# A change to a kernel

A Trainium2 kernel in raw Bass. Each change is traced through the code before it is run; then its result is given, and at the end why.

## The inputs

From the reference program:

~~~python
kernel_name = 'mk_cond_seq_d2_seqx_r4_5d115a'
~~~

The reference program's inputs, by name, type and shape:

~~~text
x: float32 [8, 256, 256]
cond_1024: float32 [8, 256]
fside_BxSx3_0: float32 [8, 256, 3]
L0_cond_norm1_w: float32 [256]
L0_cond_qkv_w: float32 [768, 256]
L0_cond_q_norm_w: float32 [16]
L0_cond_k_norm_w: float32 [16]
L0_cond_proj_w: float32 [256, 256]
L0_cond_proj_b: float32 [256]
L0_cond_norm2_w: float32 [256]
L0_cond_w1: float32 [682, 256]
L0_cond_w3: float32 [682, 256]
L0_cond_w2: float32 [256, 682]
L0_cond_ada_w: float32 [1536, 256]
L0_cond_ada_b: float32 [1536]
L1_cond_W_mod: float32 [256, 1536]
L1_cond_b_mod: float32 [1536]
L1_cond_W_qkv: float32 [256, 3072]
L1_cond_W_out: float32 [1024, 256]
L1_cond_b_out: float32 [256]
L1_cond_W1: float32 [256, 1024]
L1_cond_b1: float32 [1024]
L1_cond_W2: float32 [1024, 256]
L1_cond_b2: float32 [256]
~~~

## The kernel

This version passes the check below. Parts that the changes do not touch are left out, as marked.

~~~python
from contextlib import ExitStack
import math
import numpy as np
import concourse.bass as bass
from concourse import mybir
F32 = mybir.dt.float32
F32R = mybir.dt.float32r
ALU = mybir.AluOpType
ACT = mybir.ActivationFunctionType
AX = mybir.AxisListType
P = 128
NB = 8
PASSES = 2 * NB
NTOK = 256
TT = NTOK // P
D = 256
FT = D // P
HEADS = 16
UNITS = HEADS // 2
# ... lines 20 to 24 left out
SCALE = [16 ** -0.5, 64 ** -0.5]
NMOD = 6 * D
BANKS = 6
RING = 12
class Count:
    def __init__(self, sem, *per):
        self.sem, self.per = sem, per if len(per) == 2 else per * 2
    def at(self, n, k):
        first = min(n, NB) * self.per[0] + max(n - NB, 0) * self.per[1]
        return max(first + k, 0)
def bcast(ap, axis, n):
    a = ap.unsqueeze(axis)
    shape = list(a.shape)
    shape[axis] = n
    return a.to_broadcast(shape)
def passes(n):
    return [n] if 0 <= n < PASSES else []
def first(n):
# ... lines 43 to 48 stand in the diff
    x_src = ins["x"].rearrange("b (t p) d -> b p t d", p=P)
    y_dst = out.rearrange("b (t p) d -> b p t d", p=P)
    gates = [nc.dram_tensor(f"gates{L}", [NB, 4 * D], F32, kind="Internal").ap() for L in range(2)]
    ctx = ExitStack()
    with ctx:
        def sb(name, shape, dt=F32):
            return ctx.enter_context(nc.sbuf_tensor(name, shape, dt))
# ... lines 56 to 59 left out
        def count(name, *per):
            return Count(sem(name), *per)
# ... lines 62 to 68 left out
        X = sb("X", [P, NB, TT, D])
        pt = sb("pt", [P, RING, 512])
        qk = sb("qk", [P, 8, 2, NTOK])
# ... lines 72 to 76 left out
        vf = area[:, :].rearrange("p (s t c) -> p s t c", s=2, t=TT)
        vz = sb("vz", [P, 2, TT, HEADS, 32])
        m2 = sb("m2", [P, 2, HEADS, 12])
        hact = sb("hact", [P, 8, NTOK])
        h = sb("h", [P, 2, FT, NTOK])
# ... lines 82 to 91 stand in the diff
        dg = sb("dg", [P, TT, D])
# ... lines 93 to 101 stand in the diff
        rinv = sb("rinv", [P, NTOK])
        hss = sb("hss", [P, TT, 32])
# ... lines 104 to 114 left out
        idsum = sb("idsum", [P, 32])
# ... lines 116 to 123 left out
        V, R = ps("V"), ps("R")
# ... lines 125 to 129 left out
        s_ident, s_zero, s_half, s_sums, s_sel, s_hot = (sem(x) for x in ("s_ident", "s_zero", "s_half", "s_sums", "s_sel", "s_hot"))
# ... lines 131 to 133 left out
        g1_in, g2_in = count("g1_in", 16), count("g2_in", 16)
        stored = sem("stored")
        st1, st2 = count("st1", 3, 2), count("st2", 3, 2)
        ms1, rs1, xn_ok, h_ok = count("ms1", 1), count("rs1", 1), count("xn_ok", 1), count("h_ok", 2)
# ... lines 138 to 149 stand in the diff
        turns, turn_of = [], {}
        def free_at(what, n, *i):
            if what == "mod":
                return mod_add, 4 * n + i[0] + 1
# ... lines 154 to 164 stand in the diff
                c, k = ((sw_ok, a_ok)[i[0] % 2], i[0] // 2 + 1) if n < NB else (a_ok, i[0] + 1)
            elif i:
                c, k = dict(qT=qka, nm=nm_ok, rb=ot_ok, qk=qraw_ok)[what], i[0] + 1
            else:
                c, k = dict(pj=(pjg_ok, 1), dn=(dng_ok, 1), xnT=(h_ok, 2), h2T=(h2_ok, 2))[what]
            return c.sem, c.at(n, k)
        def claim(pe, *name):
            i = len(turns)
            if i >= BANKS:
                free, value = free_at(*turns[i - BANKS])
                pe.wait_ge(free, value)
            turns.append(name)
            turn_of[name] = i
            return T[i % BANKS], t_full[i % BANKS]
        def filled(eng, *name):
            i = turn_of[name]
            eng.wait_ge(t_full[i % BANKS], i // BANKS + 1)
            return T[i % BANKS]
# ... lines 183 to 195 stand in the diff
            mm, tr = nc.tensor.matmul, nc.tensor.transpose
            def modulation(L):
                pe.wait_ge(c_act, L + 1)
                src = (cT, cact)[L]
                for q in range(4):
                    pe.wait_ge(mod_in[L][q // 2], 16)
                    bank, full = claim(pe, "mod", L, q)
                    for k in range(FT):
                        ins = mm(bank[0:NB, 0:384], src[:, k, :], wmod[L][:, k, 384 * q:384 * q + 384], start=(k == 0), stop=(k == FT - 1))
                    ins.then_inc(full, 1)
            def modulation_T(L):
                pe.wait_ge(mod_row, L + 1)
                bank, full = claim(pe, "modT", L)
                for j, c in enumerate([256, 384, 0, 128, 1024, 1152, 768, 896]):
                    ins = tr(bank[:, 8 * j:8 * j + 8], modr[:, c:c + P], ident[0:NB, 0:NB])
                ins.then_inc(full, 1)
            def turned(name, n, src, ok):
                pe.wait_ge(ok.sem, ok.at(n, 1))
                bank, full = claim(pe, name, n)
# ... lines 215 to 218 left out
                ins.then_inc(full, 1)
            def q_and_k(n, t):
                pe.wait_ge(wqkv_in[0], 16)
                pe.wait_ge(h_ok.sem, h_ok.at(n, 2))
                bank, full = claim(pe, "qk", n, t)
                for k in range(FT):
                    ins = mm(bank[:, :], h[:, n % 2, k, t * P:(t + 1) * P], wqkv[0][:, k, 0:512], start=(k == 0), stop=(k == FT - 1))
                ins.then_inc(full, 1)
            def stack_T(n, i):
                pe.wait_ge(st_ok.sem, st_ok.at(n, 2))
                bank, full = claim(pe, "qT", n, i)
# ... lines 230 to 233 left out
                ins.then_inc(full, 1)
            def unit_qk(n, u):
                pe.wait_ge(wqkv_in[1], 16)
                pe.wait_ge(h_ok.sem, h_ok.at(n, 2))
                bank, full = claim(pe, "q1", n, u)
                for q in range(2):
                    c = q * 1024 + u * P
# ... lines 241 to 246 stand in the diff
                if n < NB:
                    for t in range(TT):
                        for k in range(FT):
                            ins = mm(bank[:, t * D:(t + 1) * D], h[:, n % 2, k, t * P:(t + 1) * P], wqkv[0][:, k, 512:768], start=(k == 0), stop=(k == FT - 1))
                else:
                    t, c = i % 2, 2048 + 512 * (i // 2)
# ... lines 253 to 268 stand in the diff
            def maxima_T(n, half):
                pe.wait_ge(max_ok.sem, max_ok.at(n, 8 * half + 8))
                bank, full = claim(pe, "nm", n, half)
# ... lines 272 to 288 stand in the diff
            def weigh_first(n, g):
                pe.wait_ge(v_ok.sem, v_ok.at(n, 2))
                pe.wait_ge(ex_ok.sem, ex_ok.at(n, 8 * g + 8))
                pe.wait_ge(o_ok.sem, o_ok.at(n, g))
                if g == 0:
                    pe.wait_ge(rc_ok.sem, rc_ok.at(n, 0))
                for hh in range(2):
                    for kt in range(TT):
                        for q in range(4):
                            hd = 8 * g + 2 * q + hh
                            mm(V[32 * q:32 * q + 32, 0:NTOK], vz[:, n % 2, kt, hd, :], prob(n, hd)[:, kt * NTOK:(kt + 1) * NTOK],
                               start=(hh + kt == 0), stop=(hh + kt == 2))
                for hh in range(2):
                    for kt in range(TT):
                        for q in range(4):
                            ins = mm(R[32 * q:32 * q + 32, 0:NTOK], oh0[:, 2 * g + hh, :], prob(n, 8 * g + 2 * q + hh)[:, kt * NTOK:(kt + 1) * NTOK],
                                     start=(g + hh + kt == 0), stop=(g + hh + kt == 3))
# ... lines 306 to 339 stand in the diff
                        ins = mm(bank[:, t * D:(t + 1) * D], osb[:, o_tile(n, k), t * P:(t + 1) * P], wo[L][:, k, :], start=(k == 0), stop=(k == KO[L] - 1))
                ins.then_inc(full, 1)
            def hidden(n, i):
                L = n // NB
                pe.wait_ge(ffn_in[L], 16 * (3 - L))
                pe.wait_ge(h2_ok.sem, h2_ok.at(n, 2))
                bank, full = claim(pe, "hid", n, i)
# ... lines 347 to 351 left out
                ins.then_inc(full, 1)
            def down(n):
                L = n // NB
                pe.wait_ge(a_ok.sem, a_ok.at(n, a_ok.per[L]))
                bank, full = claim(pe, "dn", n)
                for t in range(TT):
                    for k in range(HID[L]):
                        ins = mm(bank[:, t * D:(t + 1) * D], hact[:, k, t * P:(t + 1) * P], w2[L][:, k, :], start=(k == 0), stop=(k == HID[L] - 1))
                ins.then_inc(full, 1)
            pe.wait_ge(s_ident, 2)
# ... lines 362 to 401 stand in the diff
                    if u == 2:
# ... lines 403 to 419 stand in the diff
                            modulation_T(1)
                    if u == 4:
                        for m in first(n):
                            weigh_first(m, 0)
                        for m in first(f):
                            q_and_k(m, 0)
                            q_and_k(m, 1)
                    if u == 5:
# ... lines 428 to 434 stand in the diff
                            hidden(m, 1)
                        for m in second(b):
                            for i in range(4):
                                hidden(m, i)
                    if u == 7:
# ... lines 440 to 445 stand in the diff
            for L in range(2):
                sp.dma_start(bmod[L], ins[("ada_b", "b_mod")[L]].partition_broadcast(NB)).then_inc(const_in, 16)
# ... lines 448 to 450 left out
                if L == 0:
# ... lines 452 to 458 left out
                    sp.dma_start(X[:, 0, :, :], x_src[0]).then_inc(x_in[0], 16)
                    sp.dma_start(wqkv[0][:, :, :], ins["qkvT0"].rearrange("p (k n) -> p k n", k=FT)).then_inc(wqkv_in[0], 16)
                    sp.dma_start(X[:, 1, :, :], x_src[1]).then_inc(x_in[1], 16)
# ... lines 462 to 466 left out
            for s in range(2, NB):
                sp.dma_start(X[:, s, :, :], x_src[s]).then_inc(x_in[s], 16)
# ... lines 469 to 477 left out
            for n in range(1, PASSES + 2):
                for m in passes(n - 1):
                    sp.wait_ge(dng_ok.sem, dng_ok.at(m, 0))
                    sp.wait_ge(x2b_ok.sem, x2b_ok.at(m, 0))
                    L = m // NB
# ... lines 483 to 486 left out
                for m in second(n - 2):
                    sp.wait_ge(y_ok.sem, y_ok.at(m, 1))
                    sp.dma_start(y_dst[m - NB], X[:, m - NB, :, :]).then_inc(stored, 16)
# ... lines 490 to 495 left out
        def _(pool):
            g = nc.gpsimd
            g.memset(ident[:, :], 0.0).then_inc(s_ident, 1)
# ... lines 499 to 504 left out
            g.memset(vz[:, :, :, :, :], 0.0).then_inc(s_zero, 1)
# ... lines 506 to 512 left out
            def gated_bias(n):
# ... lines 514 to 518 left out
                g.tensor_tensor(X[:, n % NB, :, :], X[:, n % NB, :, :], bcast(g1[:, 0, :], 1, TT), ALU.add).then_inc(xr_ok.sem, 1)
            def add_projected(n):
                pool.wait_ge(xr_ok.sem, xr_ok.at(n, 1))
                pool.wait_ge(pjg_ok.sem, pjg_ok.at(n, 1))
                g.tensor_tensor(X[:, n % NB, :, :], X[:, n % NB, :, :], pg[:, :, :], ALU.add).then_inc(x2_ok.sem, 1)
            def gated_bias2(n):
# ... lines 525 to 527 left out
                g.tensor_tensor(X[:, n % NB, :, :], X[:, n % NB, :, :], bcast(g2[:, 1, :], 1, TT), ALU.add).then_inc(x2b_ok.sem, 1)
            def add_down(n):
# ... lines 530 to 535 left out
                g.tensor_tensor(X[:, n % NB, :, :], X[:, n % NB, :, :], dg[:, :, :], ALU.add).then_inc(y_ok.sem, 1)
            def cos_part(n, t):
# ... lines 538 to 542 left out
                g.tensor_tensor(o4, i4, bcast(cs[:, TT * n + t, 0, :, :], 2, HEADS), ALU.mult).then_inc(m1_ok.sem, 1)
            def head_norm(n, t):
# ... lines 545 to 563 stand in the diff
                    if u == 2:
                        for m in passes(d):
                            add_down(m)
                    if u == 4:
                        for m in passes(b):
# ... lines 569 to 581 left out
        def _(act):
            a = nc.scalar
            act.wait_ge(trig_red, 1)
# ... lines 585 to 597 stand in the diff
                for ft in range(FT):
                    a.activation(dst[:, ft, :], bank[:, ft * NTOK:(ft + 1) * NTOK], ACT.Identity,
                                 bias=ab[:, n // NB, j + 2 + ft, n % NB:n % NB + 1], scale=ab[:, n // NB, j + ft, n % NB:n % NB + 1]).then_inc(ok.sem, 1)
            def raw_heads(n, t):
                bank = filled(act, "qk", n, t)
                act.wait_ge(hss_ok.sem, hss_ok.at(n, t))
                act.wait_ge(a_ok.sem, a_ok.at(n - 4, 2))
                a.activation(sq[:, :], bank[:, :], ACT.Square, scale=0.25).then_inc(sq_ok.sem, 1)
                act.wait_ge(qf_ok.sem, qf_ok.at(n - 1, t + 1))
                a.copy(qraw[:, t, :], bank[:, :]).then_inc(qraw_ok.sem, 1)
            def heads_T(n, i):
                bank = filled(act, "qT", n, i)
# ... lines 610 to 616 stand in the diff
                    act.wait_ge(s_zero, 3)
                    for hh in range(2):
                        for t in range(TT):
                            ins = a.copy(vz[:, n % 2, t, :, :].rearrange("p (u h) c -> p u h c", h=2)[:, :, hh, 16 * hh:16 * hh + 16],
                                         bank[:, t * D:(t + 1) * D].rearrange("p (u h c) -> p u h c", h=2, c=16)[:, :, hh, :])
                        ins.then_inc(v_ok.sem, 1)
                else:
                    a.copy(vf[:, n % 2, i % 2, 512 * (i // 2):512 * (i // 2) + 512], bank[:, :]).then_inc(v_ok.sem, 1)
            def keep_maxima(n, half):
                bank = filled(act, "nm", n, half)
                a.copy(nmT[:, half, :], bank[:, 0:NTOK]).then_inc(nm_ok.sem, 1)
            def exps(n, u):
                if (n, u) == (0, 0):
# ... lines 630 to 643 stand in the diff
                for j in range(2):
                    ins = a.activation(hact[:, 2 * i + j, :], bank[:, j * NTOK:(j + 1) * NTOK], ACT.Gelu, bias=b1c[:, 2 * i + j:2 * i + j + 1])
                ins.then_inc(a_ok.sem, 1)
# ... lines 647 to 669 stand in the diff
                    if u == 1:
                        for m in first(e):
                            heads_T(m, 0)
                            heads_T(m, 1)
                    if u == 2:
# ... lines 675 to 689 stand in the diff
                            keep_weighed(m, 0)
                        for m in first(f):
                            raw_heads(m, 0)
                            raw_heads(m, 1)
                    if u == 5:
# ... lines 695 to 701 stand in the diff
                    if u == 7:
                        for m in first(b):
# ... lines 704 to 706 left out
        def _(dve):
# ... lines 708 to 721 left out
            sa, ca, kt = ang[:, 1, :, :], ang[:, 0, :, :], kk[:, 0, :, :]
            step(v.tensor_scalar(kt, sa, 1 / (2 * math.pi), magic, ALU.mult, ALU.add))
            step(v.tensor_scalar(kt, kt, magic, None, ALU.subtract))
            for c in (c1, c2, c3):
                step(v.scalar_tensor_tensor(out=sa, in0=kt, scalar=-c, in1=sa, op0=ALU.mult, op1=ALU.add))
            pi = 3.1415925
            step(v.tensor_scalar(sa, sa, pi, -pi, ALU.min, ALU.max))
            step(v.tensor_scalar(ca, sa, math.pi / 2, None, ALU.add))
            step(v.tensor_scalar(kt, ca, pi, -2 * math.pi, ALU.is_gt, ALU.mult))
# ... lines 731 to 747 stand in the diff
            v.tensor_scalar(cact[:, :, :], cact[:, :, :], 0.5, None, ALU.mult).then_inc(c_act, 2)
            def tables():
                dve.wait_ge(trig_sin, 1)
                step(v.tensor_scalar(kk[:, 1, :, :], trig[:, 1, :, :], -1.0, None, ALU.mult))
# ... lines 752 to 759 left out
            def modulation(L):
                for q in range(4):
                    bank = filled(dve, "mod", L, q)
                    v.tensor_tensor(modr[:, 384 * q:384 * q + 384], bank[0:NB, 0:384], bmod[L][:, 384 * q:384 * q + 384], ALU.add).then_inc(mod_add, 1)
# ... lines 764 to 770 left out
            def modulation_T(L):
                bank = filled(dve, "modT", L)
                for j in range(8):
                    src, to = bank[:, 8 * j:8 * j + 8], ab[:, L, j, :]
# ... lines 775 to 782 left out
            def norm_stats(n, src, st, ag, ms, st_ok_, ms_ok):
                L = n // NB
# ... lines 785 to 793 left out
                if L == 0:
                    v.tensor_tensor(ms, ag[:, :, 0], ag[:, :, 0], ALU.mult).then_inc(st_ok_.sem, 1)
                    dve.wait_ge(st_ok_.sem, st_ok_.at(n, 3))
                    v.scalar_tensor_tensor(out=ms, in0=ms, scalar=EPS[0], in1=ag[:, :, 1], op0=ALU.add, op1=ALU.add).then_inc(ms_ok.sem, 1)
                else:
                    v.tensor_scalar(ms, ag[:, :, 1], EPS[1], None, ALU.add).then_inc(ms_ok.sem, 1)
# ... lines 800 to 816 left out
            def norm2_stats(n):
                dve.wait_ge(x2_ok.sem, x2_ok.at(n, 1))
                norm_stats(n, X[:, n % NB, :, :], stat2, aggr2, msq2[:, :], st2, ms2)
            def norm2(n):
                dve.wait_ge(rs2.sem, rs2.at(n, 1))
                dve.wait_ge(h2_ok.sem, h2_ok.at(n, 0))
                normed(n, xn2, X[:, n % NB, :, :], aggr2, rstd2, xn2_ok)
            def maxima(n, u):
# ... lines 825 to 838 stand in the diff
                v.tensor_reduce(hss[:, t, :], sq[:, :].rearrange("p (h d) -> p h d", d=16), AX.X, ALU.add).then_inc(hss_ok.sem, 1)
            def sin_part(n, t):
# ... lines 841 to 848 left out
            def rotate(n, t):
# ... lines 850 to 852 left out
                v.tensor_tensor(f3, f3, m2[:, :, :, :].rearrange("p q h d -> p (q h) d"), ALU.add).then_inc(qf_ok.sem, 1)
            def scale_heads(n, t):
                dve.wait_ge(qf_ok.sem, qf_ok.at(n, t + 1))
                dve.wait_ge(hr_ok.sem, hr_ok.at(n, t + 1))
                dve.wait_ge(qka.sem, qka.at(n, 0))
# ... lines 858 to 864 stand in the diff
                dve.wait_ge(o_ok.sem, o_ok.at(n, 2 * j + 2))
                to = osb[:, o_tile(n, 2 * j):o_tile(n, 2 * j) + 2, :].rearrange("p a b -> p (a b)")
                v.tensor_tensor(to, to, bank[:, :], ALU.mult).then_inc(ot_ok.sem, 1)
            def gate_projected(n):
                bank = filled(dve, "pj", n)
                dve.wait_ge(x2_ok.sem, x2_ok.at(n, 0))
                dve.wait_ge(g1_in.sem, g1_in.at(n, 16))
                v.tensor_tensor(pg[:, :, :], bank[:, :].rearrange("p (t d) -> p t d", t=TT), bcast(g1[:, 1, :], 1, TT), ALU.mult).then_inc(pjg_ok.sem, 1)
            def gate_down(n):
                bank = filled(dve, "dn", n)
                dve.wait_ge(y_ok.sem, y_ok.at(n, 0))
                dve.wait_ge(g2_in.sem, g2_in.at(n, 16))
                v.tensor_tensor(dg[:, :, :], bank[:, :].rearrange("p (t d) -> p t d", t=TT), bcast(g2[:, 0, :], 1, TT), ALU.mult).then_inc(dng_ok.sem, 1)
# ... lines 878 to 884 stand in the diff
                v.scalar_tensor_tensor(out=hact[:, 2 * p:2 * p + 2, :].rearrange("p a b -> p (a b)"), in0=bank[:, :], scalar=0.5, in1=t1[:, p % 2, :],
                                       op0=ALU.mult, op1=ALU.mult).then_inc(a_ok.sem, 1)
            dve.wait_ge(s_half, 1)
            dve.wait_ge(const_in, 16 * 8)
            modulation(0)
# ... lines 890 to 926 stand in the diff
                    if u == 3:
                        for m in passes(b):
# ... lines 929 to 987 left out
    arrays, ins = {}, {}
# ... lines 989 to 991 left out
        ins[name] = nc.dram_tensor(f"in_{name}", a.shape, _mybir.dt.from_np(a.dtype), kind="ExternalInput").ap()
# ... lines 993 to 996 left out
~~~

## The check

Each version is built for the chip and then run in the instruction-level simulator with its race detector on. The run must end, and the outputs must be finite and agree with the reference within bounds. A version can fail by a data race, a semaphore race, a deadlock, NaN or inf, wrong values, a read of memory that it has not written, or a refusal by the build. The simulator fills memory that was never written with NaN and refuses most reads of bytes that still belong to an earlier tile. The race detector takes semaphore waits and drains, with what follows from them, as order. Queue order serves between TensorE's matmuls and transposes, except in the row-tile case below; on another engine it does not order a compute instruction's write after an earlier compute instruction's read, whatever the distance. It also counts as data races, when nothing orders them, two engines on one PSUM bank and 32-partition quadrant, reads included; two matmuls from different row tiles of one tiling mode into one bank and quadrant; and two Pool instructions in which different Q7 cores both read or both write the same 16 partitions, the cores being counted from each operand's start partition. A wait on an engine's compute instruction covers its earlier compute instructions. Most reads of SBUF or PSUM bytes last written under another tensor's name are refused, padding included.

## Change 1, to the kernel above

~~~diff
--- before.py
+++ after.py
@@ -43,6 +43,8 @@
     return [n] if 0 <= n < NB else []
 def second(n):
     return [n] if NB <= n < PASSES else []
+def coming(n):
+    return first(n + 2) + second(n + 1)
 def unit_at(n, v):
     return [(m, v % UNITS) for m in passes(n + v // UNITS)]
 def build(nc, ins, out):
@@ -82,10 +84,10 @@
         h2 = sb("h2", [P, FT, NTOK])
         xn = sb("xn", [P, TT, D])
         xn2 = sb("xn2", [P, TT, D])
-        th = sb("th", [P, 2, 512])
+        th = sb("th", [P, 512])
+        qk1 = sb("qk1", [P, 2, 2, 2, NTOK], F32R)
         t1 = sb("t1", [P, 2, 512])
         sq = t1[:, 1, :]
-        pair = vz[:, 0, :, :, :].rearrange("p t h c -> p (t h c)").rearrange("p (s c) -> p s c", s=4)
         g1 = sb("g1", [P, 2, D])
         g2 = sb("g2", [P, 2, D])
         pg = sb("pg", [P, TT, D])
@@ -93,9 +95,9 @@
         cs = sb("cs", [P, NB * TT, 2, 2, 16])
         ident = sb("ident", [P, P])
         sel0 = sb("sel0", [P, 4, P], F32R)
-        sel1 = sb("sel1", [P, UNITS, P], F32R)
         oh0 = sb("oh0", [P, 4, 32])
-        oh1 = sb("oh1", [P, UNITS, 64])
+        negm, negb = sb("negm", [P, 2, TT]), sb("negb", [P, 2, 2, TT])
+        rsum, rinv1 = sb("rsum", [P, 2, 2, TT]), sb("rinv1", [P, 2, 2, TT])
         rb0 = sb("rb0", [P, 2, P])
         nm = sb("nm", [P, 2, TT, P])
         nmT = sb("nmT", [P, 2, NTOK], F32R)
@@ -138,12 +140,13 @@
         ms2, rs2, xn2_ok, h2_ok = count("ms2", 1), count("rs2", 1), count("xn2_ok", 1), count("h2_ok", 2)
         sq_ok, qraw_ok, hss_ok, hr_ok = count("sq_ok", 2, 0), count("qraw_ok", 2, 0), count("hss_ok", 2, 0), count("hr_ok", 2, 0)
         m1_ok, m2_ok, qf_ok, st_ok = count("m1_ok", 2, 0), count("m2_ok", 2, 0), count("qf_ok", 2, 0), count("st_ok", 2, 0)
-        qka, qkd = count("qka", 4), count("qkd", 0, 4)
+        qka, qkd = count("qka", 4, 8), count("qkd", 0, 8)
         v_ok = count("v_ok", 2, 4)
-        max_ok, nm_ok, ex_ok = count("max_ok", 16), count("nm_ok", 2), count("ex_ok", 16)
-        pair_ok = count("pair_ok", 0, 16)
+        max_ok, nm_ok, ex_ok = count("max_ok", 16, 8), count("nm_ok", 2, 0), count("ex_ok", 16, 0)
+        bias_ok, unit_ok, rd_ok, pn_ok = count("bias_ok", 0, 8), count("unit_ok", 0, 16), count("rd_ok", 0, 8), count("pn_ok", 0, 16)
+        pta_ok, ptd_ok = count("pta_ok", 0, 8), count("ptd_ok", 0, 8)
         av_full, o_ok = count("av_full", 2, 8), count("o_ok", 2, 8)
-        rc_ok, ot_ok = count("rc_ok", 1), count("ot_ok", 1, 4)
+        rc_ok, ot_ok = count("rc_ok", 1, 0), count("ot_ok", 1, 0)
         xr_ok, pjg_ok, x2_ok, x2b_ok = count("xr_ok", 1), count("pjg_ok", 1), count("x2_ok", 1), count("x2b_ok", 0, 1)
         tanh_ok, sw_ok, a_ok = count("tanh_ok", 3, 0), count("sw_ok", 3, 0), count("a_ok", 3, 4)
         dng_ok, y_ok = count("dng_ok", 1), count("y_ok", 1)
@@ -154,11 +157,13 @@
             if what == "modT":
                 return mod_ab, n + 1
             if what == "s1":
-                c, k = max_ok, 2 * i[0] + i[1] + 1
+                c, k = (max_ok if n < NB else unit_ok), 2 * i[0] + i[1] + 1
+            elif what == "pT":
+                c, k = (pta_ok, ptd_ok)[i[1]], i[0] + 1
             elif what == "s2":
                 c, k = ex_ok, 2 * i[0] + i[1] + 1
             elif what == "q1":
-                c, k = (qkd if i[0] % 2 else qka), i[0] // 2 + 1
+                c, k = qkd, i[0] + 1
             elif what == "v":
                 c, k = v_ok, 2 if n < NB else i[0] + 1
             elif what == "hid":
@@ -183,13 +188,17 @@
         def bank_of(*name):
             return T[turn_of[name] % BANKS]
         def tile_of(n, hd):
-            if n < NB:
-                return slice(32 * (hd % 4), 32 * (hd % 4) + 32), 4 * (n % 2) + hd // 4
-            return slice(64 * (hd % 2), 64 * (hd % 2) + 64), hd // 2
+            return slice(32 * (hd % 4), 32 * (hd % 4) + 32), 4 * (n % 2) + hd // 4
+        def unit_tiles(u):
+            return qk1[:, u % 2, 0, :, :], qk1[:, u % 2, 1, :, :]
         def o_tile(n, i):
             return 8 + 2 * (n % 2) + i if n < NB else (UNITS * (n - NB) + i) % RING
         def prob(n, hd):
             return pt[:, (HEADS * n + hd) % RING, :]
+        def weight(n, hd):
+            return pt[:, (8 + (HEADS * (n - NB) + hd) % 6) % RING, :]
+        def weight_T(hd):
+            return pt[:, 2 + hd % 4, :]
         block = ctx.enter_context(nc.Block())
         @block.tensor
         def _(pe):
@@ -241,6 +250,27 @@
                     for k in range(FT):
                         ins = mm(bank[:, q * NTOK:(q + 1) * NTOK], wqkv[1][:, k, c:c + P], h[:, n % 2, k, :], start=(k == 0), stop=(k == FT - 1))
                 ins.then_inc(full, 1)
+            def unit_scores(n, u):
+                pe.wait_ge(qka.sem, qka.at(n, u + 1))
+                pe.wait_ge(qkd.sem, qkd.at(n, u + 1))
+                banks = [claim(pe, "s1", n, u, hh) for hh in range(2)]
+                high, low = unit_tiles(u)
+                for t in range(TT):
+                    for j, (x, y) in enumerate([(high, high), (low, high), (high, low)]):
+                        for hh in range(2):
+                            r = slice(64 * hh, 64 * hh + 64)
+                            ins = mm(banks[hh][0][:, t * NTOK:(t + 1) * NTOK], x[r, 0, t * P:(t + 1) * P], y[r, 1, :], start=(j == 0), stop=(j == 2))
+                            if t == TT - 1 and j == 2:
+                                ins.then_inc(banks[hh][1], 1)
+            def turn_weights(n, u):
+                for hh in range(2):
+                    pe.wait_ge(pn_ok.sem, pn_ok.at(n, 2 * u + hh + 1))
+                    bank, full = claim(pe, "pT", n, u, hh)
+                    src = weight(n, 2 * u + hh)
+                    for kt in range(TT):
+                        for t in range(TT):
+                            ins = tr(bank[:, kt * NTOK + t * P:kt * NTOK + (t + 1) * P], src[:, t * NTOK + kt * P:t * NTOK + (kt + 1) * P], ident[:, :])
+                    ins.then_inc(full, 1)
             def values(n, i):
                 pe.wait_ge(h_ok.sem, h_ok.at(n, 2))
                 bank, full = claim(pe, "v", n, i)
@@ -253,16 +283,12 @@
                     for k in range(FT):
                         ins = mm(bank[:, :], h[:, n % 2, k, t * P:(t + 1) * P], wqkv[1][:, k, c:c + 512], start=(k == 0), stop=(k == FT - 1))
                 ins.then_inc(full, 1)
-            def scores(n, u, units):
-                if n < NB:
-                    pe.wait_ge(qka.sem, qka.at(n, u // 2 + 1))
-                else:
-                    c = qkd if u % 2 else qka
-                    pe.wait_ge(c.sem, c.at(n, u // 2 + 1))
-                banks = [claim(pe, "s1", n, u + i // 2, i % 2) for i in range(2 * units)]
+            def scores(n, j):
+                pe.wait_ge(qka.sem, qka.at(n, j + 1))
+                banks = [claim(pe, "s1", n, 2 * j + i // 2, i % 2) for i in range(4)]
                 for t in range(TT):
                     for i, (bank, full) in enumerate(banks):
-                        r, tile = tile_of(n, 2 * u + i)
+                        r, tile = tile_of(n, 4 * j + i)
                         ins = mm(bank[:, t * NTOK:(t + 1) * NTOK], qk[r, tile, 0, t * P:(t + 1) * P], qk[r, tile, 1, :], start=True, stop=True)
                         if t == TT - 1:
                             ins.then_inc(full, 1)
@@ -272,17 +298,16 @@
                 for t in range(TT):
                     ins = tr(bank[:, t * P:(t + 1) * P], nm[:, half, t, :], ident[:, :])
                 ins.then_inc(full, 1)
-            def scores_T(n, u, units):
-                half = u // 4
+            def scores_T(n, j):
+                half = j // 2
                 pe.wait_ge(nm_ok.sem, nm_ok.at(n, half + 1))
-                banks = [claim(pe, "s2", n, u + i // 2, i % 2) for i in range(2 * units)]
+                banks = [claim(pe, "s2", n, 2 * j + i // 2, i % 2) for i in range(4)]
                 for i, (bank, _) in enumerate(banks):
-                    r, _ = tile_of(n, 2 * u + i)
-                    sel = sel0[r, (2 * u + i) // 4, :] if n < NB else sel1[r, u, :]
-                    mm(bank[:, :], sel, bcast(nmT[r, half, :], 1, 2), start=True, stop=False)
+                    r, _ = tile_of(n, 4 * j + i)
+                    mm(bank[:, :], sel0[r, j, :], bcast(nmT[r, half, :], 1, 2), start=True, stop=False)
                 for kt in range(TT):
                     for i, (bank, full) in enumerate(banks):
-                        r, tile = tile_of(n, 2 * u + i)
+                        r, tile = tile_of(n, 4 * j + i)
                         ins = mm(bank[:, kt * NTOK:(kt + 1) * NTOK], qk[r, tile, 1, kt * P:(kt + 1) * P], qk[r, tile, 0, :], start=False, stop=(kt == TT - 1))
                         if kt == TT - 1:
                             ins.then_inc(full, 1)
@@ -306,34 +331,28 @@
                 ins.then_inc(av_full.sem, 1)
             def weigh_second(n, u):
                 pe.wait_ge(v_ok.sem, v_ok.at(n, 2 if u < 4 else 4))
-                pe.wait_ge(ex_ok.sem, ex_ok.at(n, 2 * u + 2))
+                pe.wait_ge(pta_ok.sem, pta_ok.at(n, u + 1))
+                pe.wait_ge(ptd_ok.sem, ptd_ok.at(n, u + 1))
                 pe.wait_ge(o_ok.sem, o_ok.at(n, u))
-                if u == 0:
-                    pe.wait_ge(rc_ok.sem, rc_ok.at(n, 0))
                 for kt in range(TT):
                     for hh in range(2):
                         hd = 2 * u + hh
-                        mm(V[64 * hh:64 * hh + 64, 0:NTOK], vf[:, n % 2, kt, 64 * hd:64 * hd + 64], prob(n, hd)[:, kt * NTOK:(kt + 1) * NTOK],
-                           start=(kt == 0), stop=(kt == TT - 1))
-                pe.wait_ge(pair_ok.sem, pair_ok.at(n, 2 * u + 2))
-                for hh in range(2):
-                    ins = mm(R[64 * hh:64 * hh + 64, 0:NTOK], oh1[:, u, :], pair[:, (2 * u + hh) % 4, :], start=(u == 0), stop=(u == UNITS - 1))
+                        ins = mm(V[64 * hh:64 * hh + 64, 0:NTOK], vf[:, n % 2, kt, 64 * hd:64 * hd + 64], weight_T(hd)[:, kt * NTOK:(kt + 1) * NTOK],
+                                 start=(kt == 0), stop=(kt == TT - 1))
                 ins.then_inc(av_full.sem, 1)
             def spread(n, j):
                 pe.wait_ge(rc_ok.sem, rc_ok.at(n, 1))
                 bank, full = claim(pe, "rb", n, j)
                 for i in range(2):
-                    if n < NB:
-                        ins = mm(bank[:, i * NTOK:(i + 1) * NTOK], rb0[:, i, :], rinv[:, :], start=True, stop=True)
-                    else:
-                        for hh in range(2):
-                            r = slice(64 * hh, 64 * hh + 64)
-                            ins = mm(bank[r, i * NTOK:(i + 1) * NTOK], sel1[r, 2 * j + i, 0:64].bitcast(F32), rinv[r, :], start=True, stop=True)
+                    ins = mm(bank[:, i * NTOK:(i + 1) * NTOK], rb0[:, i, :], rinv[:, :], start=True, stop=True)
                 ins.then_inc(full, 1)
             def project(n):
                 L = n // NB
                 pe.wait_ge(wo_in[L], 16)
-                pe.wait_ge(ot_ok.sem, ot_ok.at(n, ot_ok.per[L]))
+                if L == 0:
+                    pe.wait_ge(ot_ok.sem, ot_ok.at(n, 1))
+                else:
+                    pe.wait_ge(o_ok.sem, o_ok.at(n, UNITS))
                 bank, full = claim(pe, "pj", n)
                 for t in range(TT):
                     for k in range(KO[L]):
@@ -362,40 +381,37 @@
             modulation(0)
             modulation_T(0)
             pe.wait_ge(s_zero, 2)
-            pe.wait_ge(s_sel, 3)
+            pe.wait_ge(s_sel, 2)
             pe.wait_ge(s_hot, 2)
             for n in range(-2, PASSES + 2):
                 b, d, e, f = n - 1, n - 2, n + 1, n + 2
                 for u in range(UNITS):
+                    if u == 0:
+                        for m in first(b):
+                            weigh_first(m, 1)
+                    for m, v in unit_at(n, u + 2):
+                        for m in second(m):
+                            unit_scores(m, v)
                     for m in second(n):
-                        scores_T(m, u, 1)
+                        turn_weights(m, u)
                     for m in first(n):
                         if u % 2 == 0:
-                            scores_T(m, u, 2)
-                    for m, v in unit_at(n, u + 6):
-                        for m in second(m):
-                            scores(m, v, 1)
+                            scores_T(m, u // 2)
                     for m, v in unit_at(n, u + 5):
                         for m in first(m):
                             if u % 2:
-                                scores(m, v, 2)
-                    for m, v in unit_at(n, u + 7):
+                                scores(m, v // 2)
+                    for m, v in unit_at(n, u + 3):
                         for m in second(m):
                             unit_qk(m, v)
-                    for m, v in unit_at(n, u - 1):
-                        for m in second(m):
-                            weigh_second(m, v)
                     if u == 0:
-                        for m in first(b):
-                            weigh_first(m, 1)
                         for m in first(d):
                             down(m)
                     if u == 1:
                         for m in second(d):
                             down(m)
-                        for m in passes(b):
-                            for j in range(ot_ok.per[m // NB]):
-                                spread(m, j)
+                        for m in first(b):
+                            spread(m, 0)
                         for m in first(e):
                             stack_T(m, 0)
                             stack_T(m, 1)
@@ -403,17 +419,17 @@
                         for m in first(e):
                             stack_T(m, 2)
                             stack_T(m, 3)
-                        for m in passes(n):
+                        for m in first(n):
                             maxima_T(m, 1)
                         for m in first(e):
                             values(m, 0)
                         for m in passes(b):
                             project(m)
-                    if 2 <= u <= 5:
+                    if u >= 4:
                         for m in second(e):
-                            values(m, u - 2)
+                            values(m, u - 4)
                     if u == 3:
-                        for m in passes(f):
+                        for m in coming(n):
                             turned("xnT", m, xn, xn_ok)
                         if n == -1:
                             modulation(1)
@@ -428,7 +444,7 @@
                         for m in passes(b):
                             turned("h2T", m, xn2, xn2_ok)
                     if u == 6:
-                        for m in passes(e):
+                        for m in first(e):
                             maxima_T(m, 0)
                         for m in first(b):
                             hidden(m, 0)
@@ -440,6 +456,9 @@
                         for m in first(b):
                             for i in range(2, 6):
                                 hidden(m, i)
+                    for m, v in unit_at(n, u - 1):
+                        for m in second(m):
+                            weigh_second(m, v)
         @block.sync
         def _(sp):
             sp.dma_start(cT[:, :, :], ins["cT"].rearrange("p (k b) -> p k b", k=FT)).then_inc(const_in, 16)
@@ -545,19 +564,11 @@
                 pool.wait_ge(hss_ok.sem, hss_ok.at(n, t + 1))
                 pool.wait_ge(st_ok.sem, st_ok.at(n - 1, t + 1))
                 g.tensor_tensor(hr[:, t, :], hss[:, t, :], mhalf[:, :], ALU.pow).then_inc(hr_ok.sem, 1)
-            def pair_up(n, u):
-                for hh in range(2):
-                    pool.wait_ge(ex_ok.sem, ex_ok.at(n, 2 * u + hh + 1))
-                    pool.wait_ge(av_full.sem, av_full.at(n, u - 1))
-                    p = prob(n, 2 * u + hh)
-                    g.tensor_tensor(pair[:, (2 * u + hh) % 4, :], p[:, 0:NTOK], p[:, NTOK:2 * NTOK], ALU.add).then_inc(pair_ok.sem, 1)
             for n in range(-2, PASSES + 2):
                 b, d, f = n - 1, n - 2, n + 2
                 for u in range(UNITS):
-                    for m in second(n):
-                        pair_up(m, u)
                     if u == 1:
-                        for m in passes(f):
+                        for m in coming(n):
                             spread1(m)
                         for m in passes(b):
                             gated_bias(m)
@@ -585,13 +596,12 @@
             a.activation(trig[:, :, :, :], ang[:, :, :, :], ACT.Sin).then_inc(trig_sin, 1)
             act.wait_ge(const_in, 16 * 8)
             a.activation(cact[:, :, :], cT[:, :, :], ACT.Tanh, scale=0.5).then_inc(c_tanh, 1)
-            act.wait_ge(s_sums, 3)
+            act.wait_ge(s_sums, 2)
             for q in range(4):
                 ins = a.copy(rb0[:, :, 32 * q:32 * q + 32].rearrange("p g (h d) -> p g h d", d=16),
                              bcast(ident[:, 32 * q:32 * q + 4].rearrange("p (g h) -> p g h", g=2), 3, 16))
             ins.then_inc(s_sel, 1)
             a.copy(sel0[:, :, :], bcast(idsum[:, 8:12], 2, P)).then_inc(s_sel, 1)
-            a.copy(sel1[:, :, :], bcast(idsum[:, 0:8], 2, P)).then_inc(s_sel, 1)
             def modulated(n, name, dst, ok, j):
                 bank = filled(act, name, n)
                 act.wait_ge(mod_ab, n // NB + 1)
@@ -610,7 +620,7 @@
                 a.copy(qk[:, 4 * (n % 2) + i, :, :].rearrange("p q c -> p (q c)"), bank[:, :]).then_inc(qka.sem, 1)
             def unit_heads(n, u):
                 bank = filled(act, "q1", n, u)
-                a.copy(qk[:, u, :, :].rearrange("p q c -> p (q c)"), bank[:, :]).then_inc(qka.sem, 1)
+                a.copy(unit_tiles(u)[0].rearrange("p q c -> p (q c)"), bank[:, :]).then_inc(qka.sem, 1)
             def keep_values(n, i):
                 bank = filled(act, "v", n, i)
                 if n < NB:
@@ -630,14 +640,30 @@
                     act.wait_ge(mod_ab, 2)
                 for hh in range(2):
                     bank = filled(act, "s2", n, u, hh)
-                    a.activation(prob(n, 2 * u + hh), bank[:, :], ACT.Exp, scale=SCALE[n // NB]).then_inc(ex_ok.sem, 1)
+                    a.activation(prob(n, 2 * u + hh), bank[:, :], ACT.Exp, scale=SCALE[0]).then_inc(ex_ok.sem, 1)
+            def unit_exps(n, u):
+                act.wait_ge(bias_ok.sem, bias_ok.at(n, u + 1))
+                if n == NB and u == 2:
+                    act.wait_ge(av_full.sem, av_full.at(NB - 1, 2))
+                for hh in range(2):
+                    bank = filled(act, "s1", n, u, hh)
+                    for t in range(TT):
+                        c = slice(t * NTOK, (t + 1) * NTOK)
+                        ins = a.activation(weight(n, 2 * u + hh)[:, c], bank[:, c], ACT.Exp, bias=negb[:, u % 2, hh, t:t + 1], scale=SCALE[1],
+                                           accum_out=rsum[:, u % 2, hh, t:t + 1])
+                    ins.then_inc(unit_ok.sem, 1)
+            def keep_turned(n, u):
+                bank = filled(act, "pT", n, u, 0)
+                if n == NB and u < 2:
+                    act.wait_ge(av_full.sem, av_full.at(NB - 1, 2))
+                a.copy(weight_T(2 * u), bank[:, :]).then_inc(pta_ok.sem, 1)
             def keep_weighed(n, i):
                 act.wait_ge(av_full.sem, av_full.at(n, i + 1))
                 a.copy(osb[:, o_tile(n, i), :], V[:, 0:NTOK]).then_inc(o_ok.sem, 1)
             def gate(n, p):
                 bank = filled(act, "hid", n, 2 * p)
-                act.wait_ge(sw_ok.sem, sw_ok.at(n, p - 1))
-                a.activation(th[:, p % 2, :], bank[:, :], ACT.Tanh, scale=0.5).then_inc(tanh_ok.sem, 1)
+                act.wait_ge(sw_ok.sem, sw_ok.at(n, p))
+                a.activation(th[:, :], bank[:, :], ACT.Tanh, scale=0.5).then_inc(tanh_ok.sem, 1)
             def gelu(n, i):
                 act.wait_ge(b1_in, 16)
                 bank = filled(act, "hid", n, i)
@@ -647,23 +673,25 @@
             for n in range(-2, PASSES + 2):
                 b, d, e, f = n - 1, n - 2, n + 1, n + 2
                 for u in range(UNITS):
+                    if u == 7:
+                        for m in second(b):
+                            for i in range(4):
+                                gelu(m, i)
+                    for m, v in unit_at(n, u - 2):
+                        for m in second(m):
+                            keep_weighed(m, v)
                     for m in second(n):
-                        exps(m, u)
+                        keep_turned(m, u)
+                    for m, v in unit_at(n, u + 2):
+                        for m in second(m):
+                            unit_exps(m, v)
+                    for m, v in unit_at(n, u + 3):
+                        for m in second(m):
+                            unit_heads(m, v)
                     for m in first(n):
                         if u % 2 == 0:
                             exps(m, u)
                             exps(m, u + 1)
-                    if u == 7:
-                        for m in second(b):
-                            for i in range(4):
-                                gelu(m, i)
-                    for m, v in unit_at(n, u + 7):
-                        for m in second(m):
-                            if v % 2 == 0:
-                                unit_heads(m, v)
-                    for m, v in unit_at(n, u - 1):
-                        for m in second(m):
-                            keep_weighed(m, v)
                     if u == 0:
                         for m in first(b):
                             keep_weighed(m, 1)
@@ -675,15 +703,15 @@
                         for m in first(e):
                             heads_T(m, 2)
                             heads_T(m, 3)
-                        for m in passes(n):
+                        for m in first(n):
                             keep_maxima(m, 1)
                         for m in first(e):
                             keep_values(m, 0)
-                    if 2 <= u <= 5:
+                    if u >= 4:
                         for m in second(e):
-                            keep_values(m, u - 2)
+                            keep_values(m, u - 4)
                     if u == 3:
-                        for m in passes(f):
+                        for m in coming(n):
                             modulated(m, "xnT", h[:, m % 2, :, :], h_ok, 0)
                     if u == 4:
                         for m in first(n):
@@ -695,7 +723,7 @@
                         for m in passes(b):
                             modulated(m, "h2T", h2, h2_ok, 4)
                     if u == 6:
-                        for m in passes(e):
+                        for m in first(e):
                             keep_maxima(m, 0)
                         for m in first(b):
                             gate(m, 0)
@@ -731,17 +759,13 @@
             step(v.tensor_tensor(ca, ca, kt, ALU.add))
             v.tensor_scalar(ca, ca, pi, -pi, ALU.min, ALU.max).then_inc(trig_red, 1)
             dve.wait_ge(s_ident, 2)
-            v.tensor_tensor(idsum[:, 0:8], ident[:, 0:8], ident[:, 64:72], ALU.add).then_inc(s_sums, 1)
             v.tensor_tensor(idsum[:, 12:16], ident[:, 0:4], ident[:, 32:36], ALU.add).then_inc(s_sums, 1)
             v.tensor_tensor(idsum[:, 16:20], ident[:, 64:68], ident[:, 96:100], ALU.add)
-            v.memset(oh0[:, :, :], 0.0)
-            v.memset(oh1[:, :, :], 0.0).then_inc(s_hot, 1)
+            v.memset(oh0[:, :, :], 0.0).then_inc(s_hot, 1)
             dve.wait_ge(s_hot, 1)
             v.tensor_tensor(idsum[:, 8:12], idsum[:, 12:16], idsum[:, 16:20], ALU.add).then_inc(s_sums, 1)
             for i in range(4):
-                v.memset(oh0[:, i, :].rearrange("p (a c) -> p a c", c=4)[:, :, i], 1.0)
-            for i in range(UNITS):
-                ins = v.memset(oh1[:, i, :].rearrange("p (a c) -> p a c", c=8)[:, :, i], 1.0)
+                ins = v.memset(oh0[:, i, :].rearrange("p (a c) -> p a c", c=4)[:, :, i], 1.0)
             ins.then_inc(s_hot, 1)
             dve.wait_ge(c_tanh, 1)
             step(v.scalar_tensor_tensor(out=cact[:, :, :], in0=cact[:, :, :], scalar=1.0, in1=cT[:, :, :], op0=ALU.add, op1=ALU.mult))
@@ -825,14 +849,38 @@
                 dve.wait_ge(s_zero, 1)
                 for hh in range(2):
                     hd = 2 * u + hh
-                    col = 32 * (hd % 4) + hd // 4 if n < NB else 64 * hh + u
+                    col = 32 * (hd % 4) + hd // 4
                     bank = filled(dve, "s1", n, u, hh)
                     if u % 4 == 0 and hh == 0:
                         dve.wait_ge(nm_ok.sem, nm_ok.at(n - 1, u // 4 + 1))
                     v.tensor_reduce(nm[:, u // 4, :, col], bank[:, :].rearrange("p (t k) -> p t k", t=TT), AX.X, ALU.max, negate=True).then_inc(max_ok.sem, 1)
+            def unit_maxima(n, u):
+                dve.wait_ge(bias_ok.sem, bias_ok.at(n, u))
+                for hh in range(2):
+                    bank = filled(dve, "s1", n, u, hh)
+                    ins = v.tensor_reduce(negm[:, hh, :], bank[:, :].rearrange("p (t k) -> p t k", t=TT), AX.X, ALU.max, negate=True)
+                ins.then_inc(max_ok.sem, 1)
+                dve.wait_ge(max_ok.sem, max_ok.at(n, u + 1))
+                v.tensor_scalar(negb[:, u % 2, :, :], negm[:, :, :], SCALE[1], None, ALU.mult).then_inc(bias_ok.sem, 1)
+            def normalise_weights(n, u):
+                dve.wait_ge(unit_ok.sem, unit_ok.at(n, 2 * u + 2))
+                v.reciprocal(rinv1[:, u % 2, :, :], rsum[:, u % 2, :, :]).then_inc(rd_ok.sem, 1)
+                dve.wait_ge(rd_ok.sem, rd_ok.at(n, u + 1))
+                for hh in range(2):
+                    for t in range(TT):
+                        x = weight(n, 2 * u + hh)[:, t * NTOK:(t + 1) * NTOK]
+                        ins = v.tensor_scalar(x, x, rinv1[:, u % 2, hh, t:t + 1], None, ALU.mult)
+                    ins.then_inc(pn_ok.sem, 1)
+            def keep_turned(n, u):
+                bank = filled(dve, "pT", n, u, 1)
+                if n == NB and u < 2:
+                    dve.wait_ge(av_full.sem, av_full.at(NB - 1, 2))
+                v.tensor_copy(weight_T(2 * u + 1), bank[:, :]).then_inc(ptd_ok.sem, 1)
             def unit_heads(n, u):
-                bank = filled(dve, "q1", n, u)
-                v.tensor_copy(qk[:, u, :, :].rearrange("p q c -> p (q c)"), bank[:, :]).then_inc(qkd.sem, 1)
+                high, low = unit_tiles(u)
+                dve.wait_ge(qka.sem, qka.at(n, u + 1))
+                v.tensor_tensor(low.rearrange("p q c -> p (q c)"), bank_of("q1", n, u)[:, :],
+                                high.bitcast(F32).rearrange("p q c -> p (q c)"), ALU.subtract).then_inc(qkd.sem, 1)
             def head_sums(n, t):
                 dve.wait_ge(sq_ok.sem, sq_ok.at(n, t + 1))
                 dve.wait_ge(hr_ok.sem, hr_ok.at(n - 1, t + 1))
@@ -858,7 +906,7 @@
                 v.tensor_tensor(stack[:, t, :, :, 0:16].rearrange("p q h c -> p (q h) c"), m1[:, t, :].rearrange("p (h d) -> p h d", d=16),
                                 bcast(hr[:, t, :], 2, 16), ALU.mult).then_inc(st_ok.sem, 1)
             def invert(n):
-                dve.wait_ge(av_full.sem, av_full.at(n, av_full.per[n // NB]))
+                dve.wait_ge(av_full.sem, av_full.at(n, 2))
                 v.reciprocal(rinv[:, :], R[:, 0:NTOK]).then_inc(rc_ok.sem, 1)
             def normalise(n, j):
                 bank = filled(dve, "rb", n, j)
@@ -878,7 +926,7 @@
             def swiglu(n, p):
                 dve.wait_ge(tanh_ok.sem, tanh_ok.at(n, p + 1))
                 dve.wait_ge(gates_out[1], 16)
-                v.scalar_tensor_tensor(out=t1[:, p % 2, :], in0=th[:, p % 2, :], scalar=1.0, in1=bank_of("hid", n, 2 * p)[:, :],
+                v.scalar_tensor_tensor(out=t1[:, p % 2, :], in0=th[:, :], scalar=1.0, in1=bank_of("hid", n, 2 * p)[:, :],
                                        op0=ALU.add, op1=ALU.mult).then_inc(sw_ok.sem, 1)
                 bank = filled(dve, "hid", n, 2 * p + 1)
                 dve.wait_ge(sw_ok.sem, sw_ok.at(n, p + 1))
@@ -890,37 +938,40 @@
             for n in range(-2, PASSES + 2):
                 b, d, e, f = n - 1, n - 2, n + 1, n + 2
                 for u in range(UNITS):
-                    for m, w in unit_at(n, u + 6):
+                    for m, w in unit_at(n, u + 1):
                         for m in second(m):
-                            maxima(m, w)
+                            normalise_weights(m, w)
+                    for m, w in unit_at(n, u + 2):
+                        for m in second(m):
+                            unit_maxima(m, w)
+                    for m in second(n):
+                        keep_turned(m, u)
+                    for m, w in unit_at(n, u + 3):
+                        for m in second(m):
+                            unit_heads(m, w)
                     for m, w in unit_at(n, u + 5):
                         for m in first(m):
                             if u % 2:
                                 maxima(m, w)
                                 maxima(m, w + 1)
-                    for m, w in unit_at(n, u + 7):
-                        for m in second(m):
-                            if w % 2:
-                                unit_heads(m, w)
                     if u == 0:
                         for m in first(e):
                             scale_heads(m, 1)
-                        for m in passes(f):
+                        for m in coming(n):
                             norm1_stats(m)
                         if n == -2:
                             modulation_T(0)
-                        for m in passes(b):
+                        for m in first(b):
                             invert(m)
                         for m in first(d):
                             gate_down(m)
                     if u == 1:
                         for m in second(d):
                             gate_down(m)
-                        for m in passes(b):
-                            for j in range(ot_ok.per[m // NB]):
-                                normalise(m, j)
+                        for m in first(b):
+                            normalise(m, 0)
                     if u == 2:
-                        for m in passes(f):
+                        for m in coming(n):
                             norm1(m)
                         if n == -2:
                             tables()
~~~

### Trace

1. The hunks in order.
- `coming(n)` = first(n+2) + second(n+1): norm1 and xnT move one pass later for the second half.
- `th` loses a slot. `qk1` (F32R, 8192 B) arrives; `pair`, `sel1` and `oh1` go; `negm`, `negb`, `rsum`, `rinv1` arrive.
- Counts change for qka, qkd, max_ok, nm_ok, ex_ok, rc_ok, ot_ok. New: bias_ok, unit_ok, rd_ok, pn_ok, pta_ok, ptd_ok.
- `free_at` changes for s1, pT, q1. `weight` and `weight_T` are new views of `pt`.
- PE: `unit_scores` and `turn_weights` are new, `scores`/`scores_T`/`spread` serve the first half only, `weigh_second` reads `weight_T`, and `project` waits on o_ok. The PE schedule is reordered: unit_qk u+7 → u+3, values(second) u=2..5 → u=4..7.
- Pool loses `pair_up`. ACT gains `unit_exps` and `keep_turned`, and `gate` uses a single `th`.
- DVE gains `unit_maxima`, `normalise_weights`, `keep_turned`, and a subtracting `unit_heads`. The setup sums shrink.

2. Space: +8192 −2048 (th) −4096 (sel1) −2048 (oh1) = 0, plus 112 B of small tensors. Growth is negligible and the total cannot be formed.

3. Setup counts. s_sums: idsum[12:16] gives 1, idsum[8:12] gives 2; ACT waits 2. s_sel: rb0 and sel0 give 2; PE waits 2. s_hot: memset 1, last stripe 2; PE waits 2. These agree.

4. Ring slots. prob(7, hd) sits at (112+hd)%12: hd 0..7 → 4..11, hd 8..15 → 0..7. weight(8, 0..3) → 8..11 and weight(8, 4..5) → 0, 1. Does unit_exps(8,0) at n=7, u=6 overwrite unread data? Slots 8..11 held prob(7, 4..7), read by weigh_first(7,0), and ACT ran `keep_weighed(m, 0)` at u=4 behind av_full(7,1). Slots 0, 1 wait for `av_full.at(NB - 1, 2)` = 16. Unit u+3 reuses unit u's slots at iteration u+1, after keep_turned(u+1) has seen pT(u+1,0), issued behind both turns of unit u. weight_T slots 2..5: keep_turned(u+2) waits on pT(u+2), issued after weigh_second(u). The ring is ordered.

5. `qk1` slot u%2. ACT unit_heads(v) waits on q1(v), issued at iteration v−3, after unit_scores(v−2) at iteration v−4. DVE waits on qka before reading the bank and `high`, and PE claims the bank again on qkd. ACT and DVE never read that bank together. In `unit_scores` row tiles 0 and 64 write different banks; t=1's start clears bits, not t=0's data, so the three-term sums hold.

6. Small DVE tensors. `negm` rewrite waits bias_ok(n,u). `negb` slot u%2 is rewritten after normalise_weights(u−2) waited on unit_ok. `rsum` reuse waits on bias_ok, which comes after the reciprocal. `rinv1`: between reciprocals of one slot stands a max_ok wait on a later DVE instruction, including the last ones, (15,5) to (15,7). RAW on `rinv1` waits rd_ok. All ordered.

7. Does claiming deadlock? A steady iteration claims s1, s1, pT, pT, q1 plus extras, so each of these five needs a bank of the previous iteration or slightly earlier, and an extra may need one of its own iteration. Number n=7 from u=4: s2 0–3, v 4; u=5: q1 5, v 6, h2T 7; u=6: s1 8–9, s2 10–13, q1 14, v 15, hid 16–17. Claim 14 needs 8, freed by unit_exps(8,0), which ACT runs before unit_heads and exps. Claim 16 needs 10, freed by exps(7,6) after unit_heads(8,1) got claim 14. For n = 9 to 14, u=7, pT needs the bank of hid(·,0), and ACT runs gelu first, before keep_turned. No cycle appears.

8. V and osb. weigh_second(8,0) waits o_ok = 16, after keep_weighed(7,1). project(n) waits o_ok(n,8), given at iteration n+1, u=1. Tile reuse begins at keep_weighed(n+1,4), at u=6, behind the project at u=2. `th`: gate(p) waits sw_ok(p), so swiglu p−1 has read it.

9. The moved `values` calls. Who orders the load of `wqkv[1]` before its first read? `unit_qk` has `pe.wait_ge(wqkv_in[1], 16)`. `values` prints `pe.wait_ge(h_ok.sem, h_ok.at(n, 2))`, then a claim, and for n ≥ NB goes straight to `mm(bank[:, :], h[...], wqkv[1][:, k, c:c + 512], ...)`. It never waits on wqkv_in[1] itself.
Before the change: unit_qk(8,0) stood where u+7=8, so n=7, u=1; values(8,0) stood at n=7, u=2. The wait came first on the PE queue.
After the change: unit_qk(8,0) stands where u+3=8, so n=7, u=5. `if u >= 4: for m in second(e): values(m, u - 4)` emits values(8,0) at n=7, u=4, with e=8. At n=7, u=4, unit_at(7,7) gives (7,7), which `second` rejects. So the first reader of `wqkv[1]` precedes every PE wait on its load.

10. Can another wait cover it? h_ok comes from ACT's modulation of xnT, mod_ab from the DVE modulation of another weight, and claim semaphores from compute. PE's earlier waits name wqkv_in[0], mod_in, wo_in[0] and ffn_in[0], other loads. The Trainium skill's DMA page says that only a DMA's full semaphore count shows its data has landed, and that completion is not FIFO per issuing engine. The lines issuing the load are left out; no printed line makes another engine wait for it. In simulated time the load most likely landed long before, so values would be right, but the order is missing on every schedule: values(8,0) and the load's write to `wqkv[1]` are unordered.

11. Weighing. Ring slots, counts, claims and operands close. What remains is the lost wait of step 9, a SBUF read by PE against a DMA write, independent of timing. No earlier failure was found, so the forecast is a data race reported at values(8,0); the residual doubt is an order hidden in the left-out load lines.

Verdict before the run: it fails with a data race (chance of passing: 14 in 100).

### Result

The version passed the check. It also gave the right result on a Trainium2 chip.

## Why change 1 passed

A near version failed with a data race:

~~~text
RaceCondition: Single-core race (core 0)
WRITE(pt) without proper synchronization with prior op READ(pt) which is PE instruction #2009, but this WRITE is only synchronized with PE instructions through #2008.
Prior Instruction I-2955 :  PE Matmult wait:S[qkd]>=9 out=[dt.float32@T5_set:[[512, 128], [1, 128]]] in=[dt.float32@ident_set:[[128, 128], [1, 128]], dt.float32@pt_set+4608:[[6144, 128], [1, 128]]] start_tensor_calc=True stop_tensor_calc=True is_transpose=True tile_size=(128, 128) tile_position=(0, 0) 
[cut]
~~~

From that version to this one:

~~~diff
--- before.py
+++ after.py
@@ -196,6 +196,6 @@
         def prob(n, hd):
             return pt[:, (HEADS * n + hd) % RING, :]
-        def weight(hd):
-            return pt[:, (8 + hd % 6) % RING, :]
+        def weight(n, hd):
+            return pt[:, (8 + (HEADS * (n - NB) + hd) % 6) % RING, :]
         def weight_T(hd):
             return pt[:, 2 + hd % 4, :]
@@ -267,5 +267,5 @@
                     pe.wait_ge(pn_ok.sem, pn_ok.at(n, 2 * u + hh + 1))
                     bank, full = claim(pe, "pT", n, u, hh)
-                    src = weight(2 * u + hh)
+                    src = weight(n, 2 * u + hh)
                     for kt in range(TT):
                         for t in range(TT):
@@ -650,5 +650,5 @@
                     for t in range(TT):
                         c = slice(t * NTOK, (t + 1) * NTOK)
-                        ins = a.activation(weight(2 * u + hh)[:, c], bank[:, c], ACT.Exp, bias=negb[:, u % 2, hh, t:t + 1], scale=SCALE[1],
+                        ins = a.activation(weight(n, 2 * u + hh)[:, c], bank[:, c], ACT.Exp, bias=negb[:, u % 2, hh, t:t + 1], scale=SCALE[1],
                                            accum_out=rsum[:, u % 2, hh, t:t + 1])
                     ins.then_inc(unit_ok.sem, 1)
@@ -869,5 +869,5 @@
                 for hh in range(2):
                     for t in range(TT):
-                        x = weight(2 * u + hh)[:, t * NTOK:(t + 1) * NTOK]
+                        x = weight(n, 2 * u + hh)[:, t * NTOK:(t + 1) * NTOK]
                         ins = v.tensor_scalar(x, x, rinv1[:, u % 2, hh, t:t + 1], None, ALU.mult)
                     ins.then_inc(pn_ok.sem, 1)
~~~

The place most easily broken is the `pt` ring where pass 8 meets pass 9. On ACT, `unit_exps(9, 0)` follows `keep_turned(8, 6)`, whose `filled(act, "pT", n, u, 0)` covers PE only through head 12's turn. Head 13's turn comes later.

With `(8 + hd % 6) % RING`, head 13 of pass 8 sits in slot 9, and so does head 1 of pass 9. The message fits: `pt_set+4608` is 9 × 512, and the prior read is a transpose. Its `S[qkd]>=9` is the claim for `pT(8, 6, 1)`, six turns after `q1(9, 0)`. #2008 is then the last transpose of head 12, and #2009 the first of head 13. The message does not name the writer; it is likely the exponential of head 1 of pass 9.

The line that holds is `(8 + (HEADS * (n - NB) + hd) % 6) % RING`. Pass 9 starts at offset 16 % 6 = 4, so heads 0 and 1 take slots 0 and 1, last used by heads 10 and 11 of unit (8, 5). Their turns precede `pT(8, 6, 0)` on PE, so the same wait covers them. Reuse stays three units apart across the boundary. The rule on waits is the check's: a wait on an engine's compute instruction covers its earlier compute instructions, not later ones.

The trace in hindsight. Step 10 went wrong. Step 9 correctly found that `values(8, 0)` now precedes `pe.wait_ge(wqkv_in[1], 16)` in `unit_qk`. Step 10 then said "the order is missing on every schedule", although it admitted that the load's own lines were not printed. A missing direct wait was taken for a missing order.

The printed code offers an indirect path that step 10 never tested: `gate_down` has `dve.wait_ge(g2_in.sem, g2_in.at(n, 16))` and then increments `dng_ok`, which frees `dn` banks that PE claims. Whether that wait, or another, carries the load's completion cannot be settled from the print. The passing run shows that some order exists, so at most a possible race was supported.

Step 4 closed the ring with "Unit u+3 reuses unit u's slots", which is right for this version. It never computed `weight(9, 0)`, the first of the pass boundaries at which the `HEADS * (n - NB)` term matters. The other numbers recounted hold.

To carry over. When a ring index is built from a head number and the ring length does not divide the heads per pass, compute the slots across the pass boundary and compare the reuse distance with the exact instruction the writer's wait covers. When a reader moves ahead of its direct wait, follow indirect waits through the claims before calling the order missing.
